# A change to a kernel

A Trainium2 kernel in raw Bass for eight cores. Each change is traced through the code before it is run; then its result is given, and at the end why.

## The inputs

The reference program's inputs, by name, type and shape, before any split over the cores:

~~~text
L0_attn_x: float32 [8, 2048, 1024]
L0_attn_Wq: float32 [1024, 1024]
L0_attn_Wk: float32 [1024, 1024]
L0_attn_Wv: float32 [1024, 1024]
L0_attn_Wo: float32 [1024, 1024]
L0_attn_gamma: float32 [1024]
L0_attn_beta: float32 [1024]
L0_attn_Wg1: float32 [1024, 64]
L0_attn_Wg2: float32 [64, 1024]
L0_ffn_W: float32 [1024, 1024]
L0_ffn_b: float32 [1024]
L0_ffn_lora_down: float32 [4, 100]
L0_ffn_lora_up: float32 [50, 4]
L0_ffn_down_aux: float32 [100, 1024]
L0_ffn_up_aux: float32 [1024, 50]
~~~

## The kernel

This version passes the check below. Parts that the changes do not touch are left out, as marked.

~~~python
import numpy as np
import ml_dtypes
import concourse.bass as bass
import concourse.mybir as mybir
from concourse.bass_utils import run_bass_kernel_spmd
F32 = mybir.dt.float32
BF16 = mybir.dt.bfloat16
I32 = mybir.dt.int32
AF = mybir.ActivationFunctionType
ALU = mybir.AluOpType
T = 2048
E = 1024
H = 16
DH = 64
CH = 128
NCH = T // CH
NPAIR = H // 2
NTILE = T // 128
TB = 256
NB = T // TB
EPS = 1e-5
NRING = 6
WQ, WK, WV, WF, WO = range(5)
BF = np.dtype(ml_dtypes.bfloat16)
def A(ten, row0, col0, dims, rowcount=None):
    stride = ten.shape[1]
    if rowcount is None:
        rowcount = ten.shape[0] - row0
    return bass.AP(ten, row0 * stride + col0, [[stride, rowcount]] + list(dims))
def _build_slopes(n):
    def po2(m):
        start = 2.0 ** (-(2.0 ** (-(np.log2(m) - 3))))
        return [start * start ** i for i in range(m)]
    if np.log2(n).is_integer():
        return po2(n)
    closest = 2 ** int(np.floor(np.log2(n)))
    return po2(closest) + _build_slopes(2 * closest)[0::2][: n - closest]
def _consts():
    s = np.array(_build_slopes(H), dtype=np.float32)
    s = (s * np.float32(1.0 + 1e-5)).astype(np.float64)
    j = np.arange(CH, dtype=np.float64)
    diff = j[None, None, :] - j[None, :, None]
    m = np.where(diff >= 0, np.exp(-s[:, None, None] * diff), 0.0)
    maskt = np.zeros((CH, H * CH))
    for w in range(2):
        for r in range(2):
            for i in range(4):
                c0 = w * 1024 + r * 512 + i * 128
                maskt[:, c0:c0 + 128] = m[2 * (4 * w + i) + r]
    lamq = np.exp(-s[:, None] * (j + 1.0)[None, :])
    lamqb = np.zeros((128, NPAIR * CH))
    for p in range(NPAIR):
        lamqb[0:64, p * CH:(p + 1) * CH] = lamq[2 * p][None, :]
        lamqb[64:128, p * CH:(p + 1) * CH] = lamq[2 * p + 1][None, :]
    lamk = np.exp(-s[:, None] * (CH - 1.0 - j)[None, :])
    lamc = np.exp(-s * CH)
    lamcols = np.zeros((128, H + NPAIR))
    lamcols[:, 0:H] = lamk.T
    for p in range(NPAIR):
        lamcols[0:64, H + p] = lamc[2 * p]
        lamcols[64:128, H + p] = lamc[2 * p + 1]
    return dict(
        maskt=maskt.astype(BF), lamqb=lamqb.astype(BF),
        lamcols=lamcols.astype(BF).astype(np.float32), identb=np.eye(128, dtype=BF))
def block_steps(b, fill):
    g, h, t = 2 * b, 2 * b + 1, 2 * b + 4
    n = len(fill)
    at = {i: [] for i in range(-1, n)}
    at[-1] += [("t1", b + 1), ("s", g, 0)]
    if b <= 2:
        at[0] += [("nt", g - 1), ("s", g, 1)] + [("qkv", g)] * (b == 1) + [("kt", g)]
        at[1] += [("y", g - 1)]
        at[3] += [("gd", b, 0)]
        at[4] += [("gd", b, 1)]
    else:
        at[-1] += [("gd", b, 0)]
        at[0] += [("s", g, 1), ("qkv", g), ("gd", b, 1), ("kt", g)]
    at[2] += [("qkv", g)] * (b == 2) + [("sv", g), ("kvm", g), ("ost", g), ("kvd", g + 1)]
    at[5] += [("no", g)]
    at[6 if n > 12 else 7] += [("nt", g)]
    at[7] += [("s", h, 0)]
    if n > 12:
        at[8] += [("y", g)]
    if n == 20:
        at[9] += [("s", h, 1), ("qkv", h)]
        at[10] += [("kt", h)]
        at[11] += [("sv", h), ("kvm", h), ("ost", h), ("kvd", h + 1)]
        at[14] += [("no", h)]
        at[16] += [("nt", h)]
        at[18] += [("y", h)]
    elif n == 16:
        at[8] += [("s", h, 1), ("qkv", h), ("kt", h)]
        at[9] += [("sv", h), ("kvm", h), ("ost", h), ("kvd", h + 1)]
        at[11] += [("no", h)]
        at[12] += [("nt", h)]
        at[14] += [("y", h)]
    else:
        at[8] += [("s", h, 1), ("kt", h), ("y", g)]
        at[9] += [("qkv", h), ("sv", h), ("kvm", h), ("ost", h), ("kvd", h + 1)]
        at[11] += [("no", h)]
    if b + 2 < NB:
        c0, c1, m0, m1 = (1, 3, 8, 10) if n == 12 else (8, 10, 12, 14) if n == 16 else (8, 12, 12, 17)
        at[c0] += [("xc", b + 2, 0)]
        at[c1] += [("xc", b + 2, 1)]
        at[m0] += [("xb", b + 2, 0)]
        at[m1] += [("xb", b + 2, 1)]
    if b + 3 < NB:
        at[n - 8 if n > 12 else 6] += [("xst", t + 2)]
        at[n - 7 if n > 12 else 7] += [("xst", t + 3)]
        at[n - 2] += [("sb", b + 3)]
    at[n - 1] += [("qh", g + 2), ("qh", h + 2)]
    s = list(at[-1])
    for i, u in enumerate(fill):
        s.append(u)
        s += at[i]
    return s
def four(kind, b):
    return [(kind, b, u) for u in range(4)]
def both(w):
    s = []
    for k in range(4):
        s += [("st", w, k, 1), ("st", w, k + 4, 0)]
    return s + [("st", w, k, 1) for k in range(4, 8)]
def make_steps():
    s = [("ld", WQ, 0), ("ld", WQ, 1), ("ld", WQ, 2), ("xst", 0), ("xst", 1), ("xn", 0), ("xt", 0),
         ("xn", 1), ("xt", 1), ("ld", WQ, 3), ("ld", WQ, 4), ("ld", WQ, 5), ("xst", 2), ("ld", WQ, 6),
         ("ld", WQ, 7), ("xst", 3), ("xn", 2), ("xn", 3)]
    s += [("ld", WK, k) for k in range(8)] + [("small",)] + [("ld", WF, k) for k in range(8)]
    s += [("st", WQ, 0, 0), ("st", WQ, 1, 0), ("xt", 2), ("st", WQ, 2, 0), ("xt", 3), ("st", WQ, 3, 0)]
    s += both(WQ) + [("lam",)]
    s += [("st", WK, k, 0) for k in range(4)] + both(WK) + [("half",)]
    s += [("ld", WV, 0), ("ld", WV, 1), ("ld", WV, 2), ("ld", WV, 3), ("ld", WV, 4), ("xst", 4), ("xst", 5), ("xn", 4), ("xn", 5)]
    s += [("ld", WV, k) for k in range(5, 8)]
    s += [("lp",), ("lu", 0), ("lu", 1), ("st", WF, 0, 0), ("t1", 0), ("st", WF, 1, 0), ("t1", 1),
          ("st", WF, 2, 0), ("st", WF, 3, 0)]
    s += both(WF)
    for k in range(8):
        s += [("st", WV, k, 0)]
        if k in (1, 2):
            s += [("xt", k + 3)]
        if k in (3, 4):
            s += [("gd", 0, k - 3)]
        if k >= 4:
            s += [("Q", 2, k - 4)]
    s += [("ld", WO, k) for k in range(6)] + [("qh", 0), ("kvd", 0), ("qh", 1), ("ld", WO, 6),
                                              ("ld", WO, 7)]
    s += [("s", 0, 0), ("V", 1, 0), ("s", 0, 1), ("kt", 0), ("V", 1, 1), ("qkv", 0),
          ("sv", 0), ("kvm", 0), ("ost", 0), ("kvd", 1), ("V", 1, 2), ("s", 1, 0), ("V", 1, 3),
          ("s", 1, 1), ("kt", 1), ("no", 0), ("K", 2, 0), ("nt", 0), ("xst", 6), ("K", 2, 1), ("qkv", 1), ("sv", 1),
          ("kvm", 1), ("ost", 1), ("kvd", 2), ("K", 2, 2), ("y", 0), ("xst", 7), ("K", 2, 3),
          ("no", 1), ("qh", 2), ("qh", 3), ("sb", 3)]
    s += block_steps(1, four("V", 2) + four("O", 0) + four("F", 2))
    for b in range(2, NB - 3):
        s += block_steps(b, four("Q", b + 1) + four("O", b - 1) + four("F", b + 1) + four("K", b + 1)
                         + four("V", b + 1))
    for b in range(NB - 3, NB - 1):
        s += block_steps(b, four("Q", b + 1) + four("O", b - 1) + four("K", b + 1) + four("V", b + 1))
    b = NB - 1
    g, h = 2 * b, 2 * b + 1
    s += [("s", g, 0), ("F", b - 1, 0), ("s", g, 1), ("qkv", g), ("kt", g), ("F", b - 1, 1),
          ("sv", g), ("ost", g), ("gd", b, 0), ("s", h, 0), ("F", b - 1, 2), ("F", b - 1, 3),
          ("s", h, 1), ("gd", b, 1), ("kvm", g), ("O", b - 1, 0), ("no", g), ("O", b - 1, 1),
          ("qkv", h), ("sv", h), ("ost", h), ("O", b - 1, 2), ("nt", g), ("O", b - 1, 3), ("F", b, 0),
          ("y", g), ("no", h), ("F", b, 1), ("F", b, 2), ("nt", h), ("F", b, 3), ("y", h),
          ("OL", 0, 0), ("OL", 0, 1), ("OL", 1, 0), ("OL", 1, 1)]
    return s
def build():
    nc = bass.Bass("TRN2", target_bir_lowering=False)
    dx = nc.dram_tensor("x", [T, E], F32, kind="ExternalInput").ap()
    dxt = nc.dram_tensor("xt", [NB * 128, 2048], F32, kind="ExternalInput").ap()
    dws = [nc.dram_tensor(n, [E, E], F32, kind="ExternalInput").ap()
           for n in ("wq", "wk", "wv", "wt", "wo")]
    dwg1 = nc.dram_tensor("wg1", [128, 512], F32, kind="ExternalInput").ap()
    dwg2 = nc.dram_tensor("wg2", [128, 512], F32, kind="ExternalInput").ap()
    dcol = nc.dram_tensor("cols", [128, 48], F32, kind="ExternalInput").ap()
    ddaux = nc.dram_tensor("daux", [100, E + 64], F32, kind="ExternalInput").ap()
    duaux = nc.dram_tensor("uauxt", [50, E + 128], F32, kind="ExternalInput").ap()
    dmaskt = nc.dram_tensor("maskt", [128, H * CH], BF16, kind="ExternalInput").ap()
    dlamqb = nc.dram_tensor("lamqb", [128, 1024], BF16, kind="ExternalInput").ap()
    didb = nc.dram_tensor("identb", [128, 128], BF16, kind="ExternalInput").ap()
    dstat = nc.dram_tensor("stat", [T, 2], F32, kind="Internal").ap()
    dy = nc.dram_tensor("y", [NB * 128, 2048], F32, kind="ExternalOutput").ap()
    cur = 16768
    off = {}
    def mk(name, shape, dt, at=None):
        nonlocal cur
        size = shape[1] * (2 if dt == BF16 else 4)
        if at is None:
            cur = (cur + 63) // 64 * 64
            at = cur
            cur += size
        off[name] = at
        return nc.alloc_sbuf_tensor_at(name, shape, dt, offset=at)
    WS = [mk(n, [128, 8192], BF16) for n in ("WQ", "WK", "WV", "WF", "WO")]
    WG1 = mk("WG1", [128, 1024], BF16)
    WG2 = mk("WG2", [128, 512], BF16)
    RING = [mk(f"RING{i}", [128, 1024], F32) for i in range(NRING)]
    XN = [mk(f"XN{i}", [128, 1024], BF16) for i in range(2)]
    XNT = [mk(f"XNT{i}", [128, 2048], BF16) for i in range(3)]
    QT = [mk(f"QT{i}", [128, 2048], BF16) for i in range(3)]
    KT = [mk(f"KT{i}", [128, 2048], BF16) for i in range(2)]
    VO = [mk(f"VO{i}", [128, 2048], BF16) for i in range(2)]
    G = [mk(f"G{i}", [128, 2048], BF16) for i in range(2)]
    TH = mk("TH", [128, 2048], F32)
    UN = mk("UN", [128, 1024], BF16)
    YT = mk("YT", [128, 2048], BF16)
    SAB = mk("SAB", [128, 2048], BF16)
    QH = [mk(f"QH{i}", [128, 1024], BF16) for i in range(2)]
    KTM = mk("KTM", [128, 1024], BF16)
    KVS = [mk(f"KVS{i}", [128, 512], BF16) for i in range(2)]
    KVD = mk("KVD", [128, 512], BF16)
    ON = mk("ON", [128, 1024], BF16)
    SG = [mk(f"SG{i}", [128, 512], F32) for i in range(2)]
    MASKT = mk("MASKT", [128, 2048], BF16)
    LAMQB = mk("LAMQB", [128, 1024], BF16)
    LAMKB = mk("LAMKB", [128, 1024], BF16)
    LAMCB = mk("LAMCB", [128, 512], BF16)
    IDB = mk("IDB", [128, 128], BF16)
    WARM = mk("WARM", [128, 1], BF16)
    TD = [mk(f"TD{i}", [128, 512], BF16) for i in range(2)]
    U4 = mk("U4", [128, 1024], BF16)
    COLS = mk("COLS", [128, 48], F32)
    HALF = mk("HALF", [128, 16], F32)
    BSX = [mk(f"BSX{i}", [128, 12], F32) for i in range(2)]
    BSO = [mk(f"BSO{i}", [128, 12], F32) for i in range(2)]
    MVX = [mk(f"MVX{i}", [128, 2], F32) for i in range(2)]
    MVO = [mk(f"MVO{i}", [128, 2], F32) for i in range(2)]
    RSO = [mk(f"RSO{i}", [128, 2], F32) for i in range(2)]
    VEX = [mk(f"VEX{i}", [128, 1], F32) for i in range(2)]
    VEO = [mk(f"VEO{i}", [128, 1], F32) for i in range(2)]
    EXPO = mk("EXPO", [128, 1], F32)
    assert cur <= 229344, f"sbuf over budget: {cur}"
    ST = [mk(f"ST{i}", [128, 512], F32, at=off[f"XN{i}"]) for i in range(2)]
    DAUXB = mk("DAUXB", [100, 1088], BF16, at=off["YT"])
    UAUXB = mk("UAUXB", [50, 1152], BF16, at=off["SAB"])
    PR = [nc.alloc_psum_tensor(f"pr{i}", [128, 512], F32) for i in range(4)]
    PS = nc.alloc_psum_tensor("ps", [128, 1024], F32)
    PO = nc.alloc_psum_tensor("po", [128, 1024], F32)
    ABANK = [PS[:, 0:512], PS[:, 512:1024], PO[:, 0:512], PO[:, 512:1024]]
    def sem(name):
        return nc.alloc_semaphore(name)
# ... lines 242 to 251 left out
    s_expo = sem("exponent_set")
    s_xmv = sem("x_mean_var")
    s_xve = sem("x_var_eps")
    s_ove = sem("o_var_eps")
    s_xrs = sem("x_rstd")
    s_xn = sem("xn_ready")
    s_xt = sem("xn_transposed")
    s_kt = sem("k_transposed")
    s_nt = sem("o_transposed")
    s_xte = sem("xnt_stored")
    s_st = [sem(f"stat{i}_stored") for i in range(2)]
    s_sb = sem("stats_spread")
    s_xc = sem("xt_centred")
    s_xb = sem("xnt_scaled")
    s_w = {(w, k): sem(f"w{w}_{k}_loaded") for w in range(5) for k in range(8)}
    s_kv0 = sem("kv_zeroed")
    s_u = sem("unit_summed")
    s_ua = sem("unit_stored_act")
    s_ud = sem("unit_stored_dve")
    s_qh = sem("qh_scaled")
    s_s = sem("scores_summed")
    s_mk = sem("scores_masked")
    s_ktm = sem("ktm_stored")
    s_o = sem("o_summed")
    s_kvm = sem("kv_summed")
    s_kvd = sem("kv_decayed")
    s_kv = sem("kv_ready")
    s_omv = sem("o_mean_var")
    s_ors = sem("o_rstd")
    s_onm = sem("o_neg_mean_rstd")
    s_no = sem("o_normed")
    s_un = sem("o_affine")
    s_y = sem("y_ready")
    s_res = sem("residual_added")
    s_fin = sem("last_residual_added")
    STEPS = make_steps()
    LOADS = [("x", t) for t in range(6)]
    for b in range(NB):
        if b + 3 < NB:
            LOADS += [("x", 2 * b + 6), ("x", 2 * b + 7), ("n", b + 3, 0), ("n", b + 3, 1)]
        LOADS += [("r", b, 0), ("r", b, 1)]
    RPOS = {e: n for n, e in enumerate(LOADS)}
    def loaded(e):
        return s_ring[RPOS[e] % NRING], 16 * (RPOS[e] // NRING + 1)
    def slot(e):
        return RING[RPOS[e] % NRING]
    TURNS = []
    for st in STEPS:
        if st[0] in ("Q", "K", "V", "F", "O", "OL", "lp", "lu", "t1", "xt", "kt", "nt", "kvm"):
            TURNS.append(st)
        elif st[0] == "gd":
            TURNS += [st + (0,), st + (1,)]
    TURN = {u: n for n, u in enumerate(TURNS)}
    OTHER = {"xt": s_xte, "kt": s_ktm, "nt": s_un, "kvm": s_kv}
    STREAM = {}
    for st in STEPS:
        if st[0] == "st" and st[2] == 7:
            STREAM[st] = [("st", "QKVF"[st[1]], st[3], u) for u in range(4)]
    SUM, EMPTIED = {}, {}
    na, nd, nu = 0, 0, 0
    for st in STEPS:
        for u in STREAM.get(st, [st + (0,), st + (1,)] if st[0] == "gd" else [st]):
            if u[0] in OTHER:
                EMPTIED[u] = (OTHER[u[0]], u[1] + 1 + (u == ("nt", NCH - 1)))
            elif u in TURN or st in STREAM:
                nu += 1
                SUM[u] = nu
                if u[0] in ("O", "OL"):
                    nd += 1
                    EMPTIED[u] = (s_ud, nd)
                else:
                    na += 1
                    EMPTIED[u] = (s_ua, na)
    BEFORE, held = {}, [None] * 4
    for st in STEPS:
        if st[0] == "st" and st[2] == 0 and st[3] == 1:
            for u in range(4):
                v = ("st", "QKVF"[st[1]], 1, u)
                BEFORE[v], held[u] = held[u], v
        for u in [st + (0,), st + (1,)] if st[0] == "gd" else [st]:
            if u in TURN:
                BEFORE[u], held[TURN[u] % 4] = held[TURN[u] % 4], u
    def bank(u):
        return PR[TURN[u] % 4]
    def bank16(u):
        return PR[TURN[u] % 4][:].bitcast(BF16)
    def summed(u):
        return s_u, SUM[u]
    def bank_free(u):
        return EMPTIED[BEFORE[u]]
    def normalised(b):
        return (s_xte, 2 * b + 2) if b < 3 else (s_xb, 2 * (b - 2))
    def last_sum(b):
        return s_u, max(SUM[u] for u in SUM if u[0] in "QKVF" and u[1] == b or u[:1] == ("st",) and u[2] == b)
    def stored(kind, b, u):
        return EMPTIED.get((kind, b, u)) or EMPTIED[("st", kind, b, u)]
    WLOADS = [(w, k) for w in (WQ, WK, WF, WV, WO) for k in range(8)]
    def stream_bank(w, b, u):
        return PR[u][:] if b else ABANK[u]
    def sp_program(sp):
        sp.dma_start(out=IDB[:], in_=didb).then_inc(s_id, 16)
        def store(b, h):
            sp.wait_ge(s_res, 4 * b + 2 * h + 2)
            n = RPOS[("r", b, h)]
            sp.dma_start(out=dy[b * 128:(b + 1) * 128, h * 1024:(h + 1) * 1024],
                         in_=RING[n % NRING][:]).then_inc(s_out[n % NRING], 16)
        nout = [0] * NRING
        for n, e in enumerate(LOADS):
            i = n % NRING
            if n >= NRING:
                old = LOADS[n - NRING]
                if old[0] == "x":
                    sp.wait_ge(s_xn if old[1] < 6 else s_xmv, old[1] + 1)
                elif old[0] == "n":
                    sp.wait_ge(s_xb, 2 * (old[1] - 3) + old[2] + 1)
                elif old[0] == "r":
                    store(old[1], old[2])
                    nout[i] += 1
                    sp.wait_ge(s_out[i], 16 * nout[i])
            if e[0] == "x":
                if e[1] in (4, 6):
                    sp.wait_ge(s_w[{4: (WF, 2), 6: (WV, 7)}[e[1]]], 16)
                src = dx[e[1] * 128:(e[1] + 1) * 128, :]
            else:
                if e == ("r", 0, 0):
                    sp.wait_ge(s_w[(WO, 3)], 16)
                src = dxt[e[1] * 128:(e[1] + 1) * 128, e[2] * 1024:(e[2] + 1) * 1024]
            sp.dma_start(out=RING[i][:], in_=src).then_inc(s_ring[i], 16)
            if e == ("x", 3):
                sp.dma_start(out=COLS[:], in_=dcol).then_inc(s_cols, 16)
            if e == ("x", 5):
                sp.wait_ge(s_w[(WV, 4)], 16)
                for dst, src in ((LAMQB, dlamqb), (MASKT, dmaskt)):
                    sp.dma_start(out=dst[:], in_=src).then_inc(s_m, 16)
        for e in LOADS[-NRING:]:
            if e[0] == "r" and e[1] < NB - 1:
                store(e[1], e[2])
                nout[RPOS[e] % NRING] += 1
        b = NB - 1
        for c in range(2):
            for u in range(2):
                n = RPOS[("r", b, u)]
                if c == 0:
                    sp.wait_ge(s_res, 4 * b + u + 1)
                else:
                    sp.wait_ge(s_fin, u + 1)
                sp.dma_start(
                    out=bass.AP(dy.tensor, b * 128 * 2048 + u * 1024 + c * 128,
                                [[2048, 128], [256, 4], [1, 128]]),
                    in_=A(RING[n % NRING], 0, c * 128, [[256, 4], [1, 128]])).then_inc(s_last, 16)
        for i in range(NRING):
            if nout[i]:
                sp.wait_ge(s_out[i], 16 * nout[i])
        sp.wait_ge(s_last, 64)
    def dve_program(dve):
        nst = 0
        def mean_var(lo, hi, bst, mv):
            nonlocal nst
            dve.bn_stats(out=bst[:, 0:6], in_=lo)
            dve.bn_stats(out=bst[:, 6:12], in_=hi).then_inc(s_bst, 1)
            nst += 1
            dve.wait_ge(s_bst, nst)
            return dve.bn_aggr(out=mv[:], in_=bst[:])
        for st in STEPS:
            kind = st[0]
            if kind == "xst":
                t = st[1]
                src = slot(("x", t))
                dve.wait_ge(*loaded(("x", t)))
                if t >= 2:
                    dve.wait_ge(s_xmv, t - 1)
                    if t < 8:
                        dve.wait_ge(s_xn, t - 1)
                    else:
                        dve.wait_ge(s_st[t % 2], 16 * ((t - 6) // 2))
                mean_var(src[:, 0:512], src[:, 512:1024], BSX[t % 2], MVX[t % 2]).then_inc(s_xmv, 1)
            elif kind == "xn":
                t = st[1]
                dve.wait_ge(s_xrs, t + 1)
                if t >= 2:
                    dve.wait_ge(s_xt, t - 1)
                dve.tensor_scalar(out=XN[t % 2][:], in0=slot(("x", t))[:],
                                  scalar1=MVX[t % 2][:, 0:1], scalar2=MVX[t % 2][:, 1:2],
                                  op0=ALU.subtract, op1=ALU.mult).then_inc(s_xn, 1)
            elif kind == "xb":
                b, h = st[1], st[2]
                dve.wait_ge(s_xc, 2 * (b - 3) + h + 1)
                dve.wait_ge(*last_sum(b - 3))
                dve.tensor_tensor(out=A(XNT[b % 3], 0, h * 1024, [[256, 4], [1, 256]]),
                                  in0=A(slot(("n", b, h)), 0, 0, [[256, 4], [1, 256]]),
                                  in1=A(ST[b % 2], 0, 1, [[0, 4], [2, 256]]),
                                  op=ALU.mult).then_inc(s_xb, 1)
            elif kind == "ost":
                g = st[1]
                dve.wait_ge(s_o, g + 1)
                if g >= 2:
                    dve.wait_ge(s_omv, g - 1)
                    dve.wait_ge(s_onm, g - 1)
                mean_var(PO[:, 0:512], PO[:, 512:1024], BSO[g % 2], MVO[g % 2]).then_inc(s_omv, 1)
            elif kind == "half":
                dve.wait_ge(s_cols, 16)
                dve.tensor_scalar(out=HALF[:], in0=COLS[:, 8:24], scalar1=0.5, scalar2=None,
                                  op0=ALU.mult).then_inc(s_half, 1)
            elif kind == "s":
                g, w = st[1], st[2]
                if g == 0 and w == 0:
                    dve.wait_ge(s_m, 2 * 16)
                dve.wait_ge(s_s, 2 * g + w + 1)
                if g >= 1:
                    dve.wait_ge(s_o, g)
                dve.tensor_tensor(out=SAB[:, w * 1024:(w + 1) * 1024], in0=PS[:],
                                  in1=MASKT[:, w * 1024:(w + 1) * 1024],
                                  op=ALU.mult).then_inc(s_mk, 1)
            elif kind == "kt":
                g = st[1]
                dve.wait_ge(s_kt, g + 1)
                if g == 0:
                    dve.wait_ge(s_lam, 1)
                if g >= 1:
                    dve.wait_ge(s_kvm, g)
                dve.tensor_tensor(out=KTM[:], in0=bank16(st), in1=LAMKB[:],
                                  op=ALU.mult).then_inc(s_ktm, 1)
            elif kind == "kvm":
                g = st[1]
                dve.wait_ge(s_kvm, g + 1)
# ... lines 477 to 479 left out
            elif kind == "y":
# ... lines 481 to 484 left out
                if b >= 1 and c == 0:
                    dve.wait_ge(*summed(("O", b - 1, 3)))
                for i in range(2 if g == NCH - 1 else 1):
                    n = 4 if g == NCH - 1 else 8
                    if i == 1:
                        dve.wait_ge(s_un, g + 2)
# ... lines 491 to 505 left out
            elif kind == "OL":
                c, u = st[1], st[2]
                n = 4 * (NB - 1) + 2 * c + u
                dve.wait_ge(*summed(st))
                dve.wait_ge(*stored("F", NB - 1, 2 * u + 1))
                dve.wait_ge(s_res, n - 1)
                dve.tensor_tensor(out=SG[n % 2][:], in0=bank(st)[:],
                                  in1=A(G[(NB - 1) % 2], 0, u * 1024 + c * 128, [[256, 4], [1, 128]]),
                                  op=ALU.mult).then_inc(s_ud, 1)
                if c == 1:
                    dve.wait_ge(*EMPTIED[st])
                    dve.wait_ge(*loaded(("r", NB - 1, u)))
                    acc = A(slot(("r", NB - 1, u)), 0, c * 128, [[256, 4], [1, 128]])
                    dve.tensor_tensor(out=acc, in0=acc,
                                      in1=A(SG[n % 2], 0, 0, [[128, 4], [1, 128]]),
                                      op=ALU.add).then_inc(s_fin, 1)
    def act_program(act):
        act.wait_ge(s_id, 16)
        act.activation(out=WARM[:], in_=IDB[:, 0:1], func=AF.Silu)
        def ffn_out(b, u, psum, st):
            if b >= 2:
                act.wait_ge(*EMPTIED[("O", b - 2, u)])
            if b == 0 and u == 0:
                act.wait_ge(s_cols, 16)
            for i in range(2):
                oc = 2 * u + i
                ins = act.activation(out=G[b % 2][:, oc * 256:(oc + 1) * 256],
                                     in_=psum[:, i * 256:(i + 1) * 256],
                                     func=AF.Silu, bias=COLS[:, oc:oc + 1])
            ins.then_inc(s_ua, 1)
        for st in STEPS:
            kind = st[0]
            if kind == "xt":
                t = st[1]
                act.wait_ge(s_xt, t + 1)
                act.activation(out=A(XNT[t // 2 % 3], 0, t % 2 * 128, [[256, 8], [1, 128]]),
                               in_=bank16(st), func=AF.Copy).then_inc(s_xte, 1)
            elif kind == "st" and st[2] == 7:
                w, b = st[1], st[3]
                for u in range(4):
                    v = ("st", "QKVF"[w], b, u)
                    act.wait_ge(*summed(v))
                    if w == WF:
                        ffn_out(b, u, stream_bank(w, b, u), v)
                    else:
                        act.activation(out=(QT, KT, VO)[w][b][:, u * 512:(u + 1) * 512],
                                       in_=stream_bank(w, b, u), func=AF.Silu).then_inc(s_ua, 1)
# ... lines 553 to 585 left out
            elif kind in ("Q", "K"):
                b, u = st[1], st[2]
                act.wait_ge(*summed(st))
                if kind == "Q" and u == 0 and b >= 3:
                    act.wait_ge(s_qh, 2 * b - 4)
                dst = QT[b % 3] if kind == "Q" else KT[b % 2]
                act.activation(out=dst[:, u * 512:(u + 1) * 512],
                               in_=bank(st)[:], func=AF.Silu).then_inc(s_ua, 1)
# ... lines 594 to 598 left out
            elif kind == "F":
                b, u = st[1], st[2]
                act.wait_ge(*summed(st))
                ffn_out(b, u, bank(st)[:], st)
            elif kind == "no":
                g = st[1]
                act.wait_ge(s_onm, g + 1)
                if g >= 1:
                    act.wait_ge(s_nt, g)
                act.activation(out=ON[:], in_=A(PO, 0, 0, [[64, 8], [512, 2], [1, 64]]),
                               func=AF.Identity, bias=RSO[g % 2][:, 1:2],
                               scale=RSO[g % 2][:, 0:1]).then_inc(s_no, 1)
            elif kind == "nt":
                g = st[1]
                act.wait_ge(s_nt, g + 1)
# ... lines 614 to 625 left out
    def pe_program(pe):
        def transposes(st, src):
            for f in range(8):
                mm = pe.matmul(bank16(st)[:, f * 128:(f + 1) * 128], src(f), IDB[:],
                               start=(f == 0), stop=(f == 7), is_transpose=True)
            return mm
        def low_rank(b, u, bank0, bank1, last=False):
            for j in range(2):
                for r, out in ((0, bank0), (1, bank1)):
                    oc = 2 * (u + r) + j
                    mm = pe.matmul(out[:, j * 256:(j + 1) * 256],
                                   U4[64 * r:64 * r + 64, oc * 128:(oc + 1) * 128],
                                   TD[b % 2][64 * r:64 * r + 64, 256 - 256 * r:512 - 256 * r],
                                   start=(j == 0 and not last), stop=(j == 1 and last),
                                   tile_position=(64 * r, 0))
                    if j == 1 and last:
                        mm.then_inc(s_u, 1)
        for st in STEPS:
            kind = st[0]
            if kind == "xt":
                t = st[1]
                if t <= 1:
# ... lines 648 to 651 left out
                if t >= 4:
                    pe.wait_ge(*bank_free(st))
                pe.wait_ge(s_xn, t + 1)
                transposes(st, lambda f: XN[t % 2][:, f * 128:(f + 1) * 128]).then_inc(s_xt, 1)
            elif kind == "kt":
                g = st[1]
                b, c = g // 2, g % 2
                pe.wait_ge(*bank_free(st))
                pe.wait_ge(*stored("K", b, 3))
                transposes(st, lambda f: KT[b % 2][:, f * 256 + c * 128:f * 256 + (c + 1) * 128]
                           ).then_inc(s_kt, 1)
            elif kind == "nt":
                g = st[1]
                pe.wait_ge(*bank_free(st))
                pe.wait_ge(s_no, g + 1)
                transposes(st, lambda f: ON[:, f * 128:(f + 1) * 128]).then_inc(s_nt, 1)
            elif kind == "st":
                w, k, b = st[1], st[2], st[3]
                pe.wait_ge(s_w[(w, k)], 16)
                if k == 0 and w == WQ:
                    if b == 0:
                        for i in range(18):
                            pe.matmul(PO[:, 512:640], IDB[:], IDB[:], start=True, stop=True)
                    pe.wait_ge(s_xte, 2 * b + 2)
                for u in range(4):
                    if k == 0 and b == 1:
# ... lines 678 to 680 left out
                    if w == WV:
                        c, n = u // 2, u % 2
                        mm = pe.matmul(stream_bank(w, b, u),
                                       XNT[b][:, k * 256 + c * 128:k * 256 + (c + 1) * 128],
                                       WS[w][:, k * 1024 + n * 512:k * 1024 + (n + 1) * 512],
                                       start=(k == 0), stop=(k == 7))
                    else:
                        for j in range(2):
                            oc = 2 * u + j
# ... lines 690 to 725 left out
            elif kind == "gd":
# ... lines 727 to 731 left out
                for i in range(2):
                    m0 = pe.matmul(bank(u0)[:, i * 256:(i + 1) * 256],
                                   WG2[0:64, (2 * d + i) * 128:(2 * d + i + 1) * 128], TD[b % 2][0:64, 0:256],
                                   start=(i == 0), stop=(i == 1), tile_position=(0, 0))
                    m1 = pe.matmul(bank(u1)[:, i * 256:(i + 1) * 256],
                                   WG2[64:128, (2 * d + i) * 128:(2 * d + i + 1) * 128],
                                   TD[b % 2][64:128, 256:512],
                                   start=(i == 0), stop=(i == 1), tile_position=(64, 0))
                m0.then_inc(s_u, 1)
                m1.then_inc(s_u, 1)
            elif kind in ("Q", "K", "F", "O"):
                b, u = st[1], st[2]
                w = {"Q": WQ, "K": WK, "F": WF, "O": WO}[kind]
                src = YT if kind == "O" else XNT[b % 3]
                pe.wait_ge(*bank_free(st))
                if kind == "F" and u % 2 == 0:
# ... lines 748 to 777 left out
            elif kind == "OL":
                c, u = st[1], st[2]
                pe.wait_ge(*bank_free(st))
                for k in range(8):
                    if k % 4 == 0:
                        pe.wait_ge(s_y, 2 * (NB - 1) + c + 1 + c * (k // 4))
                    for j in range(4):
                        oc = 4 * u + j
# ... lines 786 to 790 left out
            elif kind == "s":
# ... lines 792 to 795 left out
                if g == 0 and w == 0:
                    pe.wait_ge(*EMPTIED[("st", "V", 0, 1)])
                else:
                    pe.wait_ge(s_mk, 2 * g + w)
                for i in range(4):
# ... lines 801 to 806 left out
                mm.then_inc(s_s, 1)
            elif kind == "qkv":
                g = st[1]
                pe.wait_ge(s_qh, g + 1)
                if g == 0:
                    pe.wait_ge(s_kv0, 1)
                    pe.wait_ge(*EMPTIED[("st", "V", 0, 3)])
                else:
                    pe.wait_ge(s_kv, g)
                    pe.wait_ge(s_no, g)
                for p in range(8):
                    for r in range(2):
                        pe.matmul(PO[:, r * 512 + p * 64:r * 512 + (p + 1) * 64],
                                  QH[g % 2][r * 64:(r + 1) * 64, p * 128:(p + 1) * 128],
                                  KVS[g % 2][r * 64:(r + 1) * 64, p * 64:(p + 1) * 64],
                                  start=(p == 0), stop=False, tile_position=(64 * r, 0))
            elif kind == "sv":
                g = st[1]
                b, c = g // 2, g % 2
# ... lines 826 to 835 left out
                mm.then_inc(s_o, 1)
            elif kind == "kvm":
                g = st[1]
                b, c = g // 2, g % 2
# ... lines 840 to 848 left out
                mm.then_inc(s_kvm, 1)
    def pool_program(pool):
        pool.memset(KVS[0][:], 0.0).then_inc(s_kv0, 1)
        pool.memset(EXPO[:], -0.5).then_inc(s_expo, 1)
        pool.wait_ge(s_expo, 1)
        for st in STEPS:
            kind = st[0]
            if kind == "ld":
                w, k = st[1], st[2]
                n = WLOADS.index((w, k))
                if n == 0:
                    pool.wait_ge(s_id, 16)
                if n >= 6:
                    pool.wait_ge(s_w[WLOADS[n - 6]], 16)
                pool.dma_start(out=WS[w][:, k * 1024:(k + 1) * 1024],
                               in_=dws[w][k * 128:(k + 1) * 128, :]).then_inc(s_w[(w, k)], 16)
            elif kind == "small":
                pool.dma_start(out=DAUXB[:], in_=ddaux).then_inc(s_c, 16)
                pool.dma_start(out=UAUXB[:], in_=duaux).then_inc(s_c, 16)
                pool.dma_start(out=WG2[:], in_=dwg2).then_inc(s_c, 16)
                pool.dma_start(out=A(WG1, 0, 0, [[128, 8], [1, 64]]),
                               in_=bass.AP(dwg1.tensor, 0, [[512, 128], [64, 8], [1, 64]])
                               ).then_inc(s_c, 16)
            elif kind == "xst":
                t = st[1]
                pool.wait_ge(s_xmv, t + 1)
                if t >= 2:
                    pool.wait_ge(s_xrs, t - 1)
                pool.tensor_scalar(out=VEX[t % 2][:], in0=MVX[t % 2][:, 1:2], scalar1=EPS,
                                   scalar2=None, op0=ALU.add).then_inc(s_xve, 1)
                pool.wait_ge(s_xve, t + 1)
                pool.tensor_tensor(out=MVX[t % 2][:, 1:2], in0=VEX[t % 2][:], in1=EXPO[:],
                                   op=ALU.pow).then_inc(s_xrs, 1)
                if t >= 6:
                    pool.wait_ge(s_xrs, t + 1)
                    pool.dma_start(out=dstat[t * 128:(t + 1) * 128, :],
                                   in_=MVX[t % 2][:]).then_inc(s_st[t % 2], 16)
            elif kind == "sb":
                b = st[1]
                for i in range(2):
                    pool.wait_ge(s_st[i], 16 * (b - 2))
                if b <= 4:
                    pool.wait_ge(s_xt, 5 + b % 2)
                else:
                    pool.wait_ge(s_xb, 2 * (b - 4))
                pool.dma_start(out=ST[b % 2][:],
                               in_=bass.AP(dstat.tensor, b * 512, [[0, 128], [1, 512]])).then_inc(s_sb, 16)
            elif kind == "xc":
                b, h = st[1], st[2]
                pool.wait_ge(s_sb, 16 * (b - 2))
                pool.wait_ge(*loaded(("n", b, h)))
                acc = A(slot(("n", b, h)), 0, 0, [[256, 4], [1, 256]])
                pool.tensor_tensor(out=acc, in0=acc, in1=A(ST[b % 2], 0, 0, [[0, 4], [2, 256]]),
                                   op=ALU.subtract).then_inc(s_xc, 1)
            elif kind == "ost":
                g = st[1]
                pool.wait_ge(s_omv, g + 1)
                if g >= 2:
                    pool.wait_ge(s_no, g - 1)
                pool.tensor_scalar(out=VEO[g % 2][:], in0=MVO[g % 2][:, 1:2], scalar1=EPS,
                                   scalar2=None, op0=ALU.add).then_inc(s_ove, 1)
                pool.wait_ge(s_ove, g + 1)
                pool.tensor_tensor(out=RSO[g % 2][:, 0:1], in0=VEO[g % 2][:], in1=EXPO[:],
                                   op=ALU.pow).then_inc(s_ors, 1)
                pool.wait_ge(s_ors, g + 1)
                pool.tensor_scalar(out=RSO[g % 2][:, 1:2], in0=MVO[g % 2][:, 0:1],
                                   scalar1=RSO[g % 2][:, 0:1], scalar2=-1.0,
                                   op0=ALU.mult, op1=ALU.mult).then_inc(s_onm, 1)
            elif kind == "qh" and st[1] < NCH:
                g = st[1]
                b, c = g // 2, g % 2
                pool.wait_ge(*stored("Q", b, 3))
                if g == 0:
                    pool.wait_ge(s_m, 2 * 16)
                if g >= 2:
                    pool.wait_ge(s_o, g - 1)
                pool.tensor_tensor(out=A(QH[g % 2], 0, 0, [[128, 8], [1, 128]]),
                                   in0=A(QT[b % 3], 0, c * 128, [[256, 8], [1, 128]]),
                                   in1=A(LAMQB, 0, 0, [[128, 8], [1, 128]]),
                                   op=ALU.mult).then_inc(s_qh, 1)
            elif kind == "kvd" and st[1] < NCH - 1:
                g = st[1]
                if g == 0:
                    pool.wait_ge(s_kv0, 1)
                    pool.wait_ge(s_lam, 2)
                else:
                    pool.wait_ge(s_kv, g)
                pool.tensor_tensor(out=KVD[:], in0=KVS[g % 2][:], in1=LAMCB[:],
# ... lines 937 to 946 left out
            elif kind == "OL" and st[1] == 0:
                c, u = st[1], st[2]
                n = 4 * (NB - 1) + 2 * c + u
                e = ("r", NB - 1, u)
                pool.wait_ge(*EMPTIED[st])
                pool.wait_ge(*loaded(e))
# ... lines 953 to 955 left out
    with nc.Block() as block:
# ... lines 957 to 960 left out
        block.tensor(pe_program)
    return nc
_NC_CACHE = {}
def kernel(L0_attn_x, L0_attn_Wq, L0_attn_Wk, L0_attn_Wv, L0_attn_Wo,
# ... lines 965 to 972 left out
    def cont(a):
        return np.ascontiguousarray(a, dtype=f32)
    def beside(aux, factor, times):
        z = np.zeros((aux.shape[0], 60), dtype=f32)
        return cont(np.concatenate([aux] + [factor, z] * times, axis=1))
    wg1 = np.asarray(L0_attn_Wg1, dtype=f32).reshape(8, 128, DH)
    wg2 = np.asarray(L0_attn_Wg2, dtype=f32).reshape(DH, 4, 2, 128)
# ... lines 980 to 991 left out
    xs = np.ascontiguousarray(np.asarray(L0_attn_x, dtype=f32))
    xt = np.ascontiguousarray(
        xs.reshape(8, NB, TB, 8, 128).transpose(0, 1, 4, 3, 2).reshape(8, NB * 128, 2048))
    in_maps = [dict(shared, x=xs[b], xt=xt[b]) for b in range(8)]
    res = run_bass_kernel_spmd(nc, in_maps, core_ids=list(range(8)))
    out = np.stack([np.asarray(res.results[b]["y"], dtype=f32) for b in range(8)])
    out = out.reshape(8, NB, 128, 8, TB).transpose(0, 1, 4, 3, 2).reshape(8, T, E)
    return np.ascontiguousarray(out)
~~~

## The check

Each version is built for the chip and then run in the instruction-level simulator with its race detector on. The run must end, and the outputs must be finite and agree with the reference within bounds. A version can fail by a data race, a semaphore race, a deadlock, NaN or inf, wrong values, a read of memory that it has not written, or a refusal by the build. The simulator fills memory that was never written with NaN and refuses most reads of bytes that still belong to an earlier tile.

## Change 1, to the kernel above

~~~diff
--- before.py
+++ after.py
@@ -72,6 +72,9 @@
         at[1] += [("y", g - 1)]
         at[3] += [("gd", b, 0)]
         at[4] += [("gd", b, 1)]
+        if b == 1:
+            at[3] += [("xst", t), ("xst", t + 1)]
+            at[4] += [("xn", t), ("xn", t + 1)]
     else:
         at[-1] += [("gd", b, 0)]
         at[0] += [("s", g, 1), ("qkv", g), ("gd", b, 1), ("kt", g)]
@@ -98,8 +101,11 @@
         at[8] += [("s", h, 1), ("kt", h), ("y", g)]
         at[9] += [("qkv", h), ("sv", h), ("kvm", h), ("ost", h), ("kvd", h + 1)]
         at[11] += [("no", h)]
-    if b + 2 < NB:
-        c0, c1, m0, m1 = (1, 3, 8, 10) if n == 12 else (8, 10, 12, 14) if n == 16 else (8, 12, 12, 17)
+    if b == 1:
+        at[6] += [("xt", t)]
+        at[9] += [("xt", t + 1)]
+    if 4 <= b + 2 < NB:
+        c0, c1, m0, m1 = (8, 10, 12, 14) if n == 16 else (8, 12, 12, 17)
         at[c0] += [("xc", b + 2, 0)]
         at[c1] += [("xc", b + 2, 1)]
         at[m0] += [("xb", b + 2, 0)]
@@ -146,9 +152,9 @@
                                               ("ld", WO, 7)]
     s += [("s", 0, 0), ("V", 1, 0), ("s", 0, 1), ("kt", 0), ("V", 1, 1), ("qkv", 0),
           ("sv", 0), ("kvm", 0), ("ost", 0), ("kvd", 1), ("V", 1, 2), ("s", 1, 0), ("V", 1, 3),
-          ("s", 1, 1), ("kt", 1), ("no", 0), ("K", 2, 0), ("nt", 0), ("xst", 6), ("K", 2, 1), ("qkv", 1), ("sv", 1),
-          ("kvm", 1), ("ost", 1), ("kvd", 2), ("K", 2, 2), ("y", 0), ("xst", 7), ("K", 2, 3),
-          ("no", 1), ("qh", 2), ("qh", 3), ("sb", 3)]
+          ("s", 1, 1), ("kt", 1), ("no", 0), ("K", 2, 0), ("nt", 0), ("K", 2, 1), ("qkv", 1), ("sv", 1),
+          ("kvm", 1), ("ost", 1), ("kvd", 2), ("K", 2, 2), ("y", 0), ("K", 2, 3),
+          ("no", 1), ("qh", 2), ("qh", 3)]
     s += block_steps(1, four("V", 2) + four("O", 0) + four("F", 2))
     for b in range(2, NB - 3):
         s += block_steps(b, four("Q", b + 1) + four("O", b - 1) + four("F", b + 1) + four("K", b + 1)
@@ -285,11 +291,13 @@
     s_res = sem("residual_added")
     s_fin = sem("last_residual_added")
     STEPS = make_steps()
-    LOADS = [("x", t) for t in range(6)]
+    LOADS = [("x", t) for t in range(8)]
     for b in range(NB):
-        if b + 3 < NB:
-            LOADS += [("x", 2 * b + 6), ("x", 2 * b + 7), ("n", b + 3, 0), ("n", b + 3, 1)]
+        if 4 <= b + 3 < NB:
+            LOADS += [("n", b + 3, 0), ("n", b + 3, 1)]
         LOADS += [("r", b, 0), ("r", b, 1)]
+        if b + 4 < NB:
+            LOADS += [("x", 2 * b + 8), ("x", 2 * b + 9)]
     RPOS = {e: n for n, e in enumerate(LOADS)}
     def loaded(e):
         return s_ring[RPOS[e] % NRING], 16 * (RPOS[e] // NRING + 1)
@@ -340,7 +348,7 @@
     def bank_free(u):
         return EMPTIED[BEFORE[u]]
     def normalised(b):
-        return (s_xte, 2 * b + 2) if b < 3 else (s_xb, 2 * (b - 2))
+        return (s_xte, 2 * b + 2) if b < 4 else (s_xb, 2 * (b - 3))
     def last_sum(b):
         return s_u, max(SUM[u] for u in SUM if u[0] in "QKVF" and u[1] == b or u[:1] == ("st",) and u[2] == b)
     def stored(kind, b, u):
@@ -361,9 +369,9 @@
             if n >= NRING:
                 old = LOADS[n - NRING]
                 if old[0] == "x":
-                    sp.wait_ge(s_xn if old[1] < 6 else s_xmv, old[1] + 1)
+                    sp.wait_ge(s_xn if old[1] < 8 else s_xmv, old[1] + 1)
                 elif old[0] == "n":
-                    sp.wait_ge(s_xb, 2 * (old[1] - 3) + old[2] + 1)
+                    sp.wait_ge(s_xb, 2 * (old[1] - 4) + old[2] + 1)
                 elif old[0] == "r":
                     store(old[1], old[2])
                     nout[i] += 1
@@ -420,10 +428,10 @@
                 dve.wait_ge(*loaded(("x", t)))
                 if t >= 2:
                     dve.wait_ge(s_xmv, t - 1)
-                    if t < 8:
+                    if t < 10:
                         dve.wait_ge(s_xn, t - 1)
                     else:
-                        dve.wait_ge(s_st[t % 2], 16 * ((t - 6) // 2))
+                        dve.wait_ge(s_st[t % 2], 16 * ((t - 8) // 2))
                 mean_var(src[:, 0:512], src[:, 512:1024], BSX[t % 2], MVX[t % 2]).then_inc(s_xmv, 1)
             elif kind == "xn":
                 t = st[1]
@@ -435,7 +443,7 @@
                                   op0=ALU.subtract, op1=ALU.mult).then_inc(s_xn, 1)
             elif kind == "xb":
                 b, h = st[1], st[2]
-                dve.wait_ge(s_xc, 2 * (b - 3) + h + 1)
+                dve.wait_ge(s_xc, 2 * (b - 4) + h + 1)
                 dve.wait_ge(*last_sum(b - 3))
                 dve.tensor_tensor(out=A(XNT[b % 3], 0, h * 1024, [[256, 4], [1, 256]]),
                                   in0=A(slot(("n", b, h)), 0, 0, [[256, 4], [1, 256]]),
@@ -879,23 +887,23 @@
                 pool.wait_ge(s_xve, t + 1)
                 pool.tensor_tensor(out=MVX[t % 2][:, 1:2], in0=VEX[t % 2][:], in1=EXPO[:],
                                    op=ALU.pow).then_inc(s_xrs, 1)
-                if t >= 6:
+                if t >= 8:
                     pool.wait_ge(s_xrs, t + 1)
                     pool.dma_start(out=dstat[t * 128:(t + 1) * 128, :],
                                    in_=MVX[t % 2][:]).then_inc(s_st[t % 2], 16)
             elif kind == "sb":
                 b = st[1]
                 for i in range(2):
-                    pool.wait_ge(s_st[i], 16 * (b - 2))
-                if b <= 4:
-                    pool.wait_ge(s_xt, 5 + b % 2)
+                    pool.wait_ge(s_st[i], 16 * (b - 3))
+                if b <= 5:
+                    pool.wait_ge(s_xt, 7 + b % 2)
                 else:
-                    pool.wait_ge(s_xb, 2 * (b - 4))
+                    pool.wait_ge(s_xb, 2 * (b - 5))
                 pool.dma_start(out=ST[b % 2][:],
                                in_=bass.AP(dstat.tensor, b * 512, [[0, 128], [1, 512]])).then_inc(s_sb, 16)
             elif kind == "xc":
                 b, h = st[1], st[2]
-                pool.wait_ge(s_sb, 16 * (b - 2))
+                pool.wait_ge(s_sb, 16 * (b - 3))
                 pool.wait_ge(*loaded(("n", b, h)))
                 acc = A(slot(("n", b, h)), 0, 0, [[256, 4], [1, 256]])
                 pool.tensor_tensor(out=acc, in0=acc, in1=A(ST[b % 2], 0, 0, [[0, 4], [2, 256]]),
~~~

### Trace

1. The hunks in order.
   - `block_steps`: `xst 6, 7` after fill 3 and `xn 6, 7` after fill 4 of b=1.
   - `xt 6` after fill 6 and `xt 7` after fill 9 of b=1; `xc`/`xb` only for blocks 4 to 7.
   - `make_steps`: prologue loses `xst 6`, `xst 7`, `sb 3`.
   - `LOADS`: x 0..7 first, no n3, x 8.. placed after r. This alters ring slots and `s_ring` values.
   - `normalised`: blocks 0 to 3 by `s_xte`, later ones by `s_xb`.
   - SP: `s_xn`/`s_xmv` split at 8, `s_xb` base 4.
   - DVE: `xst` split at 10, `s_st` base 8; `xb` base 4 on `s_xc`.
   - Pool: `dstat` stores from t=8; `sb` and `xc` recounted (`s_st`, `s_xt`, `s_xb`, `s_sb`).
   - Indirectly, two more entries in `TURNS` shift PR banks.

2. The ring. Positions: x0..x7 0–7, r0 8–9, x8/x9 10–11, n4 12–13, r1 14–15, x10/x11 16–17, n5 18–19, r2 20–21, x12/x13 22–23, n6 24–25, r3 26–27, x14/x15 28–29, n7 30–31, r4 32–33, r5 34–35, r6 36–37, r7 38–39. Slot reuse:
   - x6 (slot 0) waits `s_xn` 1; x7 waits 2; r0 (slots 2, 3) waits 3 and 4; x8, x9 (slots 4, 5) wait 5 and 6.
   - n4 replaces x6, x7. These are below 8, so it waits `s_xn` 7 and 8, after `xn` has read them.
   - x10 replaces x8, read only by `xst`: `s_xmv` 9. n5 replaces n4: `s_xb` 1, 2. r6 replaces n7: `s_xb` 2*3+0+1=7, then 8, the last two of eight.
   Each reuse is guarded by its last printed reader, or by the store for r.

3. Can the SP queue block in a circle? x8 and x9, wanted by `xst 8, 9` after fills 6 and 7 of b=1, sit behind r0, whose waits are `s_xn` 3, 4 and the weight load (WO,3), all prologue work. n4 waits for `xn 6, 7`, after fill 4 of b=1; its use `xc 4` is after fill 8 of b=2. r1 follows the stores of r0, due to O 0 within b=1, and serves O 1 in b=2. x10 comes next, wanted after fill 12 of b=2. n5 waits `xb 4` (fills 12 and 17 of b=2), and r2 behind it serves O 2 in b=3. Middle trip: n6 waits `s_xb` 3, 4 in b=3 and is used in b=4; x14 follows r3, whose wait is the store of r2 in b=3, and is used after fill 12 of b=4. End: n7 waits b=4, used in b=5; r5 waits `s_xmv` 15, 16; r7 waits the stores of r4. The tail `LOADS[-6:]` stores r5 and r6 and sends r7 through `s_last`. Every wait points to earlier steps.

4. Statistics for tiles 6 and 7. DVE `xst 6` needs `s_xmv` 5 and `s_xn` 5; `xst 7` needs 6 and 6; all come from the prologue. Pool `xst 6` waits `s_xmv` 7 and `s_xrs` 5, then raises `s_xrs` to 7, which `xn 6` awaits. Pool reaches it before its later O steps, so nothing after fill 3 is required. `xn 6` also waits `s_xt` 5, meaning PE has read XN0 of tile 4; `xn 7` waits 6.

   Could `xst 8` overwrite MVX0 under `xn 6`? Its `dve.wait_ge(s_xn, t - 1)` asks 7, which is `xn 6`; `xst 9` asks 8. Pool's later write of MVX0 follows `s_xmv` 9. `xst 10` asks `s_st[0]` 16*((10-8)//2)=16, the tile 8 store; `xst 11` likewise on `s_st[1]`; t=14 asks 48, the stores of 8, 10, 12. No two increments of one `s_st` are in flight together.

5. Does `ST`, which aliases XN, overwrite live data now that XN lives longer? `sb 4` writes ST0 on `s_xt` 7+0, and the seventh transpose is `xt 6`, the last reader of XN0. `sb 5` writes ST1 on 8, which is `xt 7`. `sb 6` asks `s_xb` 2, both halves of block 4, the last readers of ST0; `sb 7` asks 4. The `s_st` waits 16, 32, 48, 64 for b=4..7 equal the stores per parity (8/9, 10/11, 12/13, 14/15). `dstat` rows of block 3 are never written, and `sb 3`, their only reader, is gone. `s_sb` for `xc` is 16*(b-3): block 4 gets the first spread. `sb 5` comes after `xc 4` on Pool, which already waited 16, so completions cannot mix.

6. XNT. `xt 6` writes `XNT[6 // 2 % 3]`, XNT0, in columns 0–127 of each 256; `xt 7` writes the other half. The old readers are block 0's PE work, all in the prologue. ACT has already waited for sums of V(1, u), which follow that work on PE, and the Trainium skill's tensor engine page states that matmuls complete in program order. So the overwrite is ordered. Readers of block 3 begin with `t1 3` at the head of b=2; `normalised(3)` is (`s_xte`, 8), reached by `xt 7`. The waits that use it at `t1` and `Q` are in left-out lines. For block 4, `normalised` gives `s_xb` 2.

   `xb 4` writes XNT1 after `last_sum(1)`; `xb 6` writes XNT0 after `last_sum(3)`, whose maximum is in the V 3 group of b=2, later on PE than `t1 3`. Its `s_xc` values are 1 and 2 for block 4, matching Pool's count from `xc 4`.

7. PSUM turns in b=1, counted from `t1 2`: 0 t1; 1 V0; 2 nt1; 3 kt2; 4 V1; 5 V2; 6 kvm2; 7 V3; 8–9 gd; 10 O0; 11–12 gd; 13 O1; 14 O2; 15 xt6; 16 O3; 17 nt2; 18 F0; 19 kt3; 20 F1; 21 kvm3; 22 xt7; 23 F2; 24 F3. `xt 6` waits for turn 11 (gd, emptied on ACT); `xt 7` for turn 18 (F0, emptied on ACT). Both take the `t >= 4` branch with `bank_free`.

   Does a new turn fall inside an F pair, where `low_rank` opens two banks at once? F0 and F1 have only kt3 between (18 and 20, two banks apart), and F2 and F3 are adjacent; `xt 7` lies between the pairs. F1's bank last held O3 (turn 16), which DVE empties before any step behind F0. The F wait lines are left out. Later turns all shift by two, and bank and predecessor are both recomputed from `TURN`.

8. Is there a circle among engines around the new turns? PE at `xt 6` needs `xn 6` (DVE, fill 4), which needs Pool at fill 3, which needs DVE `xst 6`, which needs an early load. ACT reaches `xt 6` after gd(1,1), as the bank requires. PE at `xt 7` needs F0 drained, and ACT's `ffn_out(2, 0)` asks for O(0,0), drained by DVE after fill 4. `sb 4` on Pool waits `s_xt` 7 after fill 10, with `xt 6` four fills earlier. The waits descend in step order, so the circle does not form.

9. Operand legality and values: the new tiles use the existing `xn` and transpose instructions with the same shapes and dtypes. ACT's two writes cover all 256 token columns of each of eight groups. No allocation is added.

10. Forecast: no race, deadlock or unwritten read appears in the printed lines. The riskiest new access is the `ST` DMA over XN0, closed by `pool.wait_ge(s_xt, 7 + b % 2)`. Next is the reuse of XNT0, closed by PE order and ACT's wait on `s_xt` 7. The remaining doubt is the left-out waits on `normalised`. A pass is expected.

Verdict before the run: it passes the check (chance of passing: 89 in 100).

### Result

The version passed the check. It also gave the right result on a Trainium2 chip.

## Why change 1 passed

A near version deadlocked:

~~~text
DeadlockException: Deadlock detected!
simulate(): machine quiescent with 5 timeline(s) still parked — deadlock:
  Core 0: PE waits for ACT, ACT waits for DVE, DVE waits for PE.
  Core 0: PE is stuck at I-3612 (EventSemaphore, just before kernel.py:741): unit_stored_act (Sem177) is 63 and must be >= 69. ACT I-1602 (Activation, kernel.py:591) would add 1, but comes 2 instructions after I-1600, where ACT is stuck; 111 more instructions would add to it.
[cut]
~~~

From that version to this one:

~~~diff
--- before.py
+++ after.py
@@ -73,7 +73,7 @@
         at[3] += [("gd", b, 0)]
         at[4] += [("gd", b, 1)]
-    if b == 1:
-        at[3] += [("xst", t), ("xst", t + 1)]
-        at[4] += [("xn", t), ("xn", t + 1)]
+        if b == 1:
+            at[3] += [("xst", t), ("xst", t + 1)]
+            at[4] += [("xn", t), ("xn", t + 1)]
     else:
         at[-1] += [("gd", b, 0)]
~~~

It holds because the new `if b == 1:` sits inside the `if b <= 2:` branch, so `else:` still pairs with `b <= 2`.

In the near version the `if b == 1:` stood at function level and captured the `else:`. Block 1 was unharmed, and b≥3 still took `else:`, but b=2 took both bodies: `("gd", 2, 0)`, `("gd", 2, 1)`, `("s", 4, 1)`, `("qkv", 4)` and `("kt", 4)` were listed again.

The rule comes from the code: `TURN`, `SUM`, `EMPTIED` and `BEFORE` are keyed by the step, so a repeated step keeps only its last entry. Recounted for the near version, `s_ua` is 63 after `t1 3`. The order then gives gd 64–65, Q(3,0) 66, gd 67–68, Q(3,1) 69. At the second gd(2,0), its first bank was last held by Q(3,1), so `bank_free` asks 69 for both copies.

The first copy stands ahead of Q(3,1) on PE, so it asks for a store of work that PE has not issued. The message has exactly 63 and 69. The message places PE just before line 741. With the eight lines that the change adds above it, that is gd's first matmul, `m0 = pe.matmul(bank(u0)...`, so PE stands in the waits of gd, which are left out. The ACT and DVE links of the printed circle are not shown.

The trace in hindsight. The forecast was right. Steps 7 and 8 decided it: turns 0 to 24 of b=1 recount as written, `xt 6` waits for turn 11, `xt 7` for turn 18, and the waits descend in step order.

The ring positions, the `s_st` values 16 to 64 and the `s_xb` values also recount. No step examined which `if` the `else:` follows, the place where the near version broke; step 1 listed the steps as added without the nesting.

Step 6 leaned on left-out lines for ACT's wait on V(1, u); the printed `act.wait_ge(*summed(st))` for K(2, u) gives the same order. Step 7 left the F waits unseen, and `normalised` waits were unseen too. The result settles these doubts for this program.

To carry over. When a change adds an `if` beside an existing `if`/`else` in a generator of steps, check which `if` the `else:` now follows and list the steps of every block for repeats, since tables keyed by step keep only the last entry.
